# A change to a kernel

A Trainium2 kernel in Tile for eight cores. Each change is traced through the code before it is run; then its result is given, and at the end why.

## The inputs

From the reference program:

~~~python
kernel_name = 'mk_macaron_d1_jaxref_r4_77af8a'
~~~

The reference program's inputs, by name, type and shape, before any split over the cores:

~~~text
L0_attn_hidden_states: bfloat16 [8, 512, 256]
L0_attn_Wq: bfloat16 [256, 256]
L0_attn_bq: bfloat16 [256]
L0_attn_Wk: bfloat16 [256, 256]
L0_attn_bk: bfloat16 [256]
L0_attn_Wv: bfloat16 [256, 256]
L0_attn_bv: bfloat16 [256]
L0_attn_Wo: bfloat16 [256, 256]
L0_attn_bo: bfloat16 [256]
L0_attn_pos_bias: bfloat16 [16, 128, 128]
L0_ffn_macro_w: bfloat16 [256, 4]
L0_ffn_micro_w: bfloat16 [4, 256, 2]
L0_ffn_gate_w: bfloat16 [8, 256, 512]
L0_ffn_up_w: bfloat16 [8, 256, 512]
L0_ffn_down_w: bfloat16 [8, 512, 256]
~~~

## The kernel

This version passes the check below. Parts that the changes do not touch are left out, as marked.

~~~python
import concourse.bass as bass
import concourse.tile as tile
from concourse import mybir
from concourse.libnrt import PhysicalAddress, logical_to_physical_core_id
from concourse.replica_groups import get_dma_mask_from_physical
BF = mybir.dt.bfloat16
F16 = mybir.dt.float16
F32 = mybir.dt.float32
I32 = mybir.dt.int32
ALU = mybir.AluOpType
ACT = mybir.ActivationFunctionType
AX = mybir.AxisListType.X
# ... lines 13 to 16 left out
def kernel(tc, ins, outs):
    nc = tc.nc
    V, S, G, T = nc.vector, nc.scalar, nc.gpsimd, nc.tensor
# ... lines 20 to 26 left out
    ):
        xb = [cp.tile([128, 2, 256], BF, name=f"xb{h}") for h in range(2)]
        xr = x_in.rearrange("(t p) d -> p t d", p=128)
        nc.sync.dma_start(out=xb[0][:], in_=xr[:, 0:2, :])
        wma = cp.tile([128, 2, 4], BF, name="wma")
        nc.scalar.dma_start(out=wma[:], in_=W["ffn_macro_w"].rearrange("(k p) g -> p k g", p=128))
        wmi = cp.tile([128, 8, 2], BF, name="wmi")
# ... lines 34 to 36 left out
        gw = [[cp.tile([128, 2, 512], BF, name=f"gw{g}{e}") for e in range(2)] for g in range(4)]
        uw = [[cp.tile([128, 2, 512], BF, name=f"uw{g}{e}") for e in range(2)] for g in range(4)]
        dw = [[cp.tile([128, 4, 256], BF, name=f"dw{g}{e}") for e in range(2)] for g in range(4)]
        for g in range(4):
            for e in range(2):
                nc.sync.dma_start(out=gw[g][e][:], in_=W["ffn_gate_w"][2 * g + e].rearrange("(k p) f -> p k f", p=128))
                nc.sync.dma_start(out=uw[g][e][:], in_=W["ffn_up_w"][2 * g + e].rearrange("(k p) f -> p k f", p=128))
                nc.sync.dma_start(out=dw[g][e][:], in_=W["ffn_down_w"][2 * g + e].rearrange("(k p) d -> p k d", p=128))
        wq = cp.tile([128, 2, 256], BF, name="wq")
        wk = cp.tile([128, 2, 256], BF, name="wk")
        wv = cp.tile([128, 2, 256], BF, name="wv")
        wo = cp.tile([128, 2, 256], BF, name="wo")
        for t, n in ((wq, "attn_Wq"), (wk, "attn_Wk"), (wv, "attn_Wv"), (wo, "attn_Wo")):
            nc.sync.dma_start(out=t[:], in_=W[n].rearrange("(k p) d -> p k d", p=128))
        bvec_b = cp.tile([128, 3, 2], BF, name="bvec_b")
        for i, n in enumerate(("attn_bq", "attn_bk", "attn_bv")):
            nc.sync.dma_start(out=bvec_b[:, i, :], in_=W[n].rearrange("(k p) -> p k", p=128))
        bo_b = cp.tile([128, 256], BF, name="bo_b")
        nc.sync.dma_start(out=bo_b[:], in_=W["attn_bo"][None, :].broadcast_to([128, 256]))
        bias_b = cp.tile([128, 16, 128], BF, name="bias_b")
        nc.sync.dma_start(out=bias_b[:], in_=W["attn_pos_bias"].rearrange("h q k -> q h k"))
        ops = []
# ... lines 59 to 90 stand in the diff
        ENG = {"V": V, "S": S, "G": G, "PE": T, "Q": nc.sync}
        mode = {"now": False}
        turn = iter(range(100000))
        class Res:
            def __init__(self, kind):
                self.kind, self.frees, self.tile = kind, 0, None
                self.slot = next(turn) % 2
        class Op:
            pass
        def op(eng, dur, fn, deps=(), alloc=(), free=(), after=()):
            o = Op()
            o.cand = [(e, d) for e, d in zip(eng, dur)] if isinstance(eng, (list, tuple)) else [(eng, dur)]
            o.fn, o.deps, o.after = fn, [d for d in deps if d is not None], list(after)
            o.alloc = [alloc] if isinstance(alloc, Res) else list(alloc)
            o.free = [free] if isinstance(free, Res) else list(free)
            for r in o.free:
                r.frees += 1
            o.end = None
            o.idx = len(ops)
            if mode["now"]:
                if fn:
                    o.eng, o.end = o.cand[0][0], 0.0
                    fn(ENG[o.eng])
                return o
            ops.append(o)
            return o
# ... lines 117 to 120 left out
        def run_order():
            avail = {k: [(0.0, i) for i in range(n)] for k, n in slots.items()}
            free_at = {"PE": 1.0, "V": 1.0, "S": 1.0, "G": 2.9, "Q": 1.0}
            order = []
            for token in ORDER:
                o, e = ops[int(token[:-1])], {"P": "PE"}.get(token[-1], token[-1])
                assert all(d.end is not None for d in o.deps + o.after)
                t = max([free_at[e]] + [d.end + LAT[d.eng] for d in o.deps] + [min(avail[r.kind])[0] for r in o.alloc])
                o.eng, o.end = e, t + dict(o.cand)[e]
                free_at[e] = o.end
                for r in o.alloc:
# ... lines 132 to 134 left out
                for r in o.free:
                    r.frees -= 1
                    r.last = max(getattr(r, "last", 0.0), o.end)
                    if r.frees == 0:
                        avail[r.kind].append((r.last + 0.2, r.slot))
                order.append(o)
# ... lines 141 to 150 left out
        def pair(r):
            r.tile = pp.tile([128, 2, 512], F32, name=f"pair{r.slot}", bufs=1, offset=4096 * r.slot)
            return r.tile
# ... lines 154 to 162 left out
        S.activation(out=warm[:], in_=warm[:], func=ACT.Silu)
        onesb = cp.tile([128, 128], BF, name="onesb")
# ... lines 165 to 167 left out
        identb = cp.tile([128, 128], BF, name="identb")
        G.affine_select(out=identb[:], in_=onesb[:], pattern=[[1, 128]], compare_op=ALU.is_equal, fill=0.0, base=0, channel_multiplier=-1)
# ... lines 170 to 172 left out
        G.affine_select(out=tri16[:], in_=onesb[:], pattern=[[1, 128]], compare_op=ALU.is_gt, fill=0.0, base=0, channel_multiplier=-1)
# ... lines 174 to 186 left out
        G.tensor_copy(ident16[:], identb[:])
# ... lines 188 to 190 left out
        V.tensor_scalar(out=par_i[:], in0=par_i[:], scalar1=4, scalar2=1, op0=ALU.logical_shift_right, op1=ALU.bitwise_and)
# ... lines 192 to 196 left out
        def f_setup(_):
# ... lines 198 to 204 left out
            G.tensor_copy(ident32[:], identb[:])
# ... lines 206 to 211 left out
        tt = 4.6
        for g in range(4):
            for e in range(2):
                for dst in (aG, aU, aD):
                    tt += 0.794
                    dst[g, e] = arrival(tt)
        aW = arrival(tt + 2.0)
        aB = arrival(tt + 5.2)
# ... lines 220 to 222 left out
        def router_mm(out, xT_k, k, start, stop):
            T.matmul(out[:, 0:4], lhsT=xT_k, rhs=wma[:, k, :], start=start, stop=stop, skip_group_check=True)
            T.matmul(out[:, 4:12].rearrange("p (g e) -> p g e", e=2), lhsT=xT_k, rhs=wmi_k[:, k], start=False, stop=stop, skip_group_check=True)
        rcs = Res("bank")
        def f_cs(_):
            b = bank(rcs)
            for k in range(2):
                T.matmul(b[:, 0:4], lhsT=onesb[:], rhs=wma[:, k, :], start=(k == 0), stop=(k == 1), skip_group_check=True)
            for k in range(2):
                T.matmul(b[:, 4:12].rearrange("p (g e) -> p g e", e=2), lhsT=onesb[:], rhs=wmi_k[:, k], start=(k == 0), stop=(k == 1), skip_group_check=True)
        o_cs = op("PE", 0.11, f_cs, [aR], alloc=rcs)
        o_ncs = op("V", 0.08, lambda e: V.tensor_scalar(out=ncs[:], in0=rcs.tile[:, 0:12], scalar1=-1.0, scalar2=None, op0=ALU.mult), [o_cs], free=rcs)
# ... lines 235 to 244 left out
            o = op("G", 0.16, lambda _: G.tensor_scalar(out=var[:].unsqueeze(2), in0=mv[:, :, 1:2], scalar1=1e-5, scalar2=None, op0=ALU.add), deps)
            o = op("G", 0.66, lambda _: G.tensor_tensor(out=rstd[:], in0=var[:], in1=mhalf[:], op=ALU.pow), [o])
            return rstd, o
        def normalise(out16, xt, mv, rstd, deps, eng):
            res = []
            for t in range(2):
                def f(e, t=t):
                    e.tensor_scalar(out=out16[:, t, :], in0=xt[:, t, :], scalar1=mv[:, t, 0:1], scalar2=rstd[:, t:t + 1], op0=ALU.subtract, op1=ALU.mult)
                res.append(op(eng, [{"V": 0.31, "G": 1.2}[x] for x in eng], f, deps))
            return res
        def logits_b16(xt, lg, mv, dx, dst):
            r1, r2 = Res("bank"), Res("bank")
            def f(e):
                tv = bank(r1)[:].bitcast(BF)
                for t in range(2):
                    for k in range(2):
                        T.transpose(tv[:, (2 * t + k) * 128:(2 * t + k + 1) * 128], xt[:, t, k * 128:(k + 1) * 128], identb[:])
            o = op("PE", 0.43, f, [dx], alloc=r1)
            xT = new([128, 4, 128], BF, "xT")
            o = op("S", 0.48, lambda e: S.copy(xT[:].rearrange("p a b -> p (a b)"), r1.tile[:].bitcast(BF)[:, 0:512]), [o], free=r1)
# ... lines 265 to 269 left out
            o = op("PE", 0.22, f2, [o, aR], alloc=r2)
            def f3(e):
                for t in range(2):
                    V.scalar_tensor_tensor(out=lg[:, t, :], in0=ncs[:], scalar=mv[:, t, 0:1], in1=r2.tile[:, t * 12:(t + 1) * 12], op0=ALU.mult, op1=ALU.add)
            return op("V", 0.29, f3, [o, o_ncs] + dst, free=r2)
        def logits_f32(xt, t, lg, mv, dx, dst):
            r1, r2 = Res("bank"), Res("bank")
            def f(e):
                b = bank(r1)
                for k in range(2):
                    T.transpose(b[:, k * 128:(k + 1) * 128], xt[:, t, k * 128:(k + 1) * 128], ident32[:])
            o = op("PE", 0.6, f, [dx], alloc=r1)
            hi = new([128, 2, 128], F16, "hi")
            lo = new([128, 2, 128], F16, "lo")
            oh = op("S", 0.3, lambda e: S.copy(hi[:].rearrange("p a b -> p (a b)"), r1.tile[:, 0:256]), [o], free=r1)
            ol = op("V", 0.33, lambda e: V.tensor_tensor(out=lo[:].rearrange("p a b -> p (a b)"), in0=r1.tile[:, 0:256], in1=hi[:].rearrange("p a b -> p (a b)"), op=ALU.subtract), [oh], free=r1)
# ... lines 286 to 291 left out
            return op("V", 0.15, lambda e: V.scalar_tensor_tensor(out=lg[:, t, :], in0=ncs[:], scalar=mv[:, t, 0:1], in1=r2.tile[:, 0:12], op0=ALU.mult, op1=ALU.add), [o] + dst, free=r2)
# ... lines 293 to 304 left out
        def route(xt, lg, mv, C, dlg, dst, xeng):
            NS = 4 * C
# ... lines 307 to 316 left out
            P = new([128, 2, NS], F16, "P")
            xg = st.xg = new([128, 2, NS], F16, "xg")
            o_mx = op("V", 0.08, lambda e: V.tensor_reduce(out=mx[:], in_=lg[:, :, 0:4], axis=AX, op=ALU.max), dlg)
            def f(e):
                for t in range(2):
                    V.scalar_tensor_tensor(out=ge[:, t, :], in0=lg[:, t, 0:4], scalar=mx[:, t, :], in1=pw[:], op0=ALU.is_ge, op1=ALU.mult)
            o = op("V", 0.27, f, [o_mx])
            o = op("V", 0.08, lambda e: V.tensor_reduce(out=gm[:], in_=ge[:], axis=AX, op=ALU.max), [o])
            o_oh = op("V", 0.08, lambda e: V.tensor_tensor(out=oh[:], in0=ge[:], in1=gm[:].broadcast_to([128, 2, 4]), op=ALU.is_equal), [o])
            r = Res("bank")
            def f(e):
                b = bank(r)
                T.matmul(b[:, 0:8], lhsT=ones16[0:1, :], rhs=base[C][:], start=True, stop=False, skip_group_check=True)
                T.matmul(b[:, 0:8], lhsT=tri16[:], rhs=oh[:].rearrange("p a b -> p (a b)"), start=False, stop=False, skip_group_check=True)
                T.matmul(b[:, 4:8], lhsT=ones16[:], rhs=oh[:, 0, :], start=False, stop=True, skip_group_check=True)
                for t in range(2):
                    T.matmul(b[:, 8:12], lhsT=ones16[:], rhs=oh[:, t, :], start=(t == 0), stop=(t == 1), skip_group_check=True)
            o = op("PE", 0.16, f, [o_oh], alloc=r)
            def f(e):
                for t in range(2):
                    V.scalar_tensor_tensor(out=junk[:, t, :], in0=r.tile[:, 4 * t:4 * t + 4], scalar=1.0, in1=oh[:, t, :], op0=ALU.mult, op1=ALU.mult, accum_out=slot[:, t, :])
            o_sl = op("V", 0.16, f, [o], free=r)
            st.o_cm = op("V", 0.08, lambda e: V.tensor_reduce(out=cmax[:, st.n:st.n + 1], in_=r.tile[:, 8:12], axis=AX, op=ALU.max), [o], free=r)
# ... lines 340 to 343 left out
                o_P.append(op("V", 0.23, lambda e, t=t: V.tensor_scalar(out=P[:, t, :], in0=iota16[:, 0:NS], scalar1=slot[:, t, :], scalar2=None, op0=ALU.is_equal), [o_sl]))
# ... lines 345 to 347 left out
                def f(e, k=k, rg=rg):
                    b = bank(rg)
                    for t in range(2):
                        T.matmul(b[:, 0:NS], lhsT=xn[:, t, k * 128:(k + 1) * 128], rhs=P[:, t, :], start=(t == 0), stop=(t == 1))
                o = op("PE", mmt(2, NS), f, o_xn + o_P, alloc=rg)
                st.o_xg.append(op(["V", "S"], [0.46, 0.38], lambda e, k=k, rg=rg: copy(e, xg[:, k, :], rg.tile[:, 0:NS]), [o], free=rg))
            dgs = new([128, 2, 128], F16, "dgs")
            srow = new([128, 256], F16, "srow")
            o_dg = [op(["V", "G"], [0.165, 0.575], lambda e, t=t: e.tensor_scalar(out=dgs[:, t, :], in0=ident16[:], scalar1=slot[:, t, :], scalar2=None, op0=ALU.mult), [o_sl]) for t in range(2)]
            rp = Res("bank")
            def f(e):
                T.matmul(bank(rp)[:, 0:256], lhsT=ones16[:], rhs=dgs[:].rearrange("p t q -> p (t q)"), start=True, stop=True)
            o = op("PE", 0.135, f, o_dg, alloc=rp)
            o = op(["S", "V"], [0.27, 0.33], lambda e: copy(e, srow[:], rp.tile[:, 0:256]), [o], free=rp)
            Pt = st.Pt = new([128, 4, 256], F16, "Pt")
            def f(e):
                for g in range(4):
                    e.tensor_scalar(out=Pt[0:C, g, :], in0=srow[0:C, :], scalar1=sid[C][0:C, g:g + 1], scalar2=None, op0=ALU.is_equal)
# ... lines 366 to 371 left out
            w1 = op("G", 0.13, lambda e: G.tensor_copy(s3[:, :, 0:1], mx[:]), [o_mx])
            def f(e):
                for t in range(2):
                    G.tensor_tensor(out=m4[:, t], in0=lg[:, t, 4:12].rearrange("p (g e) -> p e g", e=2), in1=oh[:, t, :].unsqueeze(1).broadcast_to([128, 2, 4]), op=ALU.mult)
            w2 = op("G", 0.32, f, [o_oh])
            w2 = op("V", 0.085, lambda e: V.tensor_reduce(out=s3[:, :, 1:3], in_=m4[:], axis=AX, op=ALU.add), [w2])
            w2 = op("G", 0.15, lambda e: G.tensor_tensor(out=s3[:], in0=s3[:], in1=rstd[:].unsqueeze(2).broadcast_to([128, 2, 3]), op=ALU.mult), [w1, w2, o_r])
            w2 = op("S", 0.1, lambda e: S.activation(out=sg[:], in_=s3[:], func=ACT.Tanh, scale=0.5), [w2])
            w2 = op("G", 0.16, lambda e: G.tensor_scalar(out=sg[:], in0=sg[:], scalar1=0.5, scalar2=0.5, op0=ALU.mult, op1=ALU.add), [w2])
            def f(e):
                G.tensor_scalar(out=den[:, :, 0:1], in0=sg[:, :, 0:1], scalar1=1e-9, scalar2=None, op0=ALU.add)
                G.tensor_tensor(out=den[:, :, 1:2], in0=sg[:, :, 1:2], in1=sg[:, :, 2:3], op=ALU.add)
                G.tensor_scalar(out=den[:, :, 1:2], in0=den[:, :, 1:2], scalar1=1e-9, scalar2=None, op0=ALU.add)
            w2 = op("G", 0.6, f, [w2])
            w2 = op("G", 0.98, lambda e: G.tensor_tensor(out=den[:], in0=den[:], in1=mone[:], op=ALU.pow), [w2])
            def f(e):
                G.tensor_tensor(out=wm[:], in0=sg[:, :, 0:1], in1=den[:, :, 0:1], op=ALU.mult)
                G.tensor_tensor(out=wm[:], in0=wm[:], in1=den[:, :, 1:2], op=ALU.mult)
                G.tensor_scalar(out=wm[:], in0=wm[:], scalar1=0.5, scalar2=None, op0=ALU.mult)
                G.tensor_tensor(out=we[:], in0=sg[:, :, 1:3], in1=wm[:].broadcast_to([128, 2, 2]), op=ALU.mult)
            w2 = op("G", 1.0, f, [w2])
            rw = Res("bank")
            def f(e):
                b = bank(rw)
                for g in range(4):
                    for t in range(2):
                        T.matmul(b[0:C, 2 * g:2 * g + 2], lhsT=P[:, t, g * C:(g + 1) * C], rhs=we[:, t, :], start=(t == 0), stop=(t == 1))
            o = op("PE", 0.35, f, [w2] + o_P, alloc=rw)
            wsl = st.wsl = new([128, 8], F32, "wsl")
            st.o_wsl = op("V", 0.075, lambda e: V.tensor_copy(wsl[0:C, :], rw.tile[0:C, 0:8]), [o], free=rw)
            return st
        def experts(st, g, racc, deps=()):
# ... lines 404 to 442 left out
            def fy(_):
                yt["y"] = hp.tile([128, 256], F16, name="y")
                V.scalar_tensor_tensor(out=yt["y"][0:C, :], in0=ry.tile[0:C, 256:512], scalar=st.wsl[0:C, 2 * g + 1:2 * g + 2], in1=yt["y0"][0:C, :], op0=ALU.mult, op1=ALU.add)
            o = op("S", 0.36, fy0, dn + [st.o_wsl], alloc=ryt)
            o = op("V", 0.4, fy, [o], free=ry)
            def fc(_):
                if racc.tile is None:
                    accb(racc)
                for t in range(2):
                    T.matmul(racc.tile[:, t * 256:(t + 1) * 256], lhsT=st.Pt[0:C, g, t * 128:(t + 1) * 128], rhs=yt["y"][0:C, :], start=(g == 0 and t == 0), stop=(g == 3), skip_group_check=True)
            oc = op("PE", mmt(2, 256), fc, [o, st.o_Pt, getattr(racc, "lastop", None)], alloc=[racc] if g == 0 else [], free=ryt)
# ... lines 454 to 456 left out
        q16 = cp.tile([128, 2, 512], F16, name="q16")
        kz = [cp.tile([128, 2, 512], F16, name=f"kz{i}") for i in range(2)]
# ... lines 459 to 462 left out
        outb = [[cp.tile([128, 256], BF, name=f"outb{h}{t}") for t in range(2)] for h in range(2)]
        every = [[cp.tile([128, 8, 256], BF, name=f"every{h}{t}") for t in range(2)] for h in range(2)]
# ... lines 465 to 470 left out
        bvrep = cp.tile([128, 2, 128], BF, name="bvrep")
        st1 = []
        for hf in range(2):
# ... lines 474 to 477 left out
            st1.append(route(xb[hf], lg, mv, C1, [dl], ds, ["V"] if hf == 0 else ["G"]))
        def f_bias_consts(_):
            G.tensor_copy(bvec[:], bvec_b[:])
            G.tensor_scalar(out=bq4[:], in0=bvec[:, 0, :], scalar1=0.25, scalar2=None, op0=ALU.mult)
            for i in range(2):
                G.tensor_tensor(out=bke[:, i, :], in0=bvec[:, 1, :], in1=em[:, i:i + 1].broadcast_to([128, 2]), op=ALU.mult)
# ... lines 484 to 486 left out
        rbo = Res("bank")
# ... lines 488 to 491 left out
        o_bo = op("PE", 0.27, f_bo, [o_bc], alloc=rbo)
        o_bo = op("V", 0.33, lambda e: V.tensor_tensor(out=boT[:], in0=rbo.tile[:, 0:256], in1=bo_b[:], op=ALU.add), [o_bo], free=rbo)
        racc1 = [Res("acc") for _ in range(2)]
# ... lines 495 to 498 left out
        def residual1(hf, oc):
            res = []
            for t in range(2):
                res.append(op("V", 0.33, lambda e, t=t: V.tensor_tensor(out=x1[hf][:, t, :], in0=xb[hf][:, t, :], in1=racc1[hf].tile[:, t * 256:(t + 1) * 256], op=ALU.add), [oc], free=racc1[hf]))
            o_x1[hf] = res
        def kz_copy(e, out, in_, c, i):
            if e is S:
                S.activation(out=out, in_=in_, func=ACT.Identity, bias=bke[:, i, c:c + 1], scale=em[:, i:i + 1])
            else:
                V.tensor_scalar(out=out, in0=in_, scalar1=bvec[:, 1, c:c + 1], scalar2=em[:, i:i + 1], op0=ALU.add, op1=ALU.mult)
        def attn_proj(hf):
# ... lines 510 to 515 left out
            for t in range(2):
                o_xn.append(op(["V", "G"], [0.27, 0.9], lambda e, t=t: e.tensor_scalar(out=xn2[:, t, :], in0=x1[hf][:, t, :], scalar1=mv[:, t, 0:1], scalar2=None, op0=ALU.subtract), [ds[t]]))
                o_dg.append(op("V", 0.165, lambda e, t=t: e.tensor_scalar(out=dg[:, t, :], in0=ident16[:], scalar1=rstd[:, t:t + 1], scalar2=None, op0=ALU.mult), [o_r]))
            o_x1b[hf] = op("G", 1.2, lambda e: G.tensor_tensor(out=x1[hf][:], in0=x1[hf][:], in1=boT[:].unsqueeze(1).broadcast_to([128, 2, 256]), op=ALU.add), o_xn + [o_bo])
            tok = slice(hf * 256, hf * 256 + 256)
            rt = Res("bank")
            def f(e):
                b = bank(rt)
                for k in range(2):
                    for t in range(2):
                        T.matmul(b[:, k * 256 + t * 128:k * 256 + (t + 1) * 128], lhsT=xn2[:, t, k * 128:(k + 1) * 128], rhs=dg[:, t, :], start=True, stop=True, skip_group_check=True)
            o = op("PE", 0.3, f, o_xn + o_dg, alloc=rt)
            o_xT = op(["S", "V"], [0.5, 0.6], lambda e: copy(e, xnT[:, :, tok], rt.tile[:].rearrange("p (k t) -> p k t", k=2)), [o], free=rt)
            o_qk[hf] = []
            for c in range(2):
                rq = Res("bank")
                def f(e, c=c, rq=rq):
                    b = bank(rq)
                    for k in range(2):
                        T.matmul(b[:, 0:256], lhsT=wq[:, k, c * 128:(c + 1) * 128], rhs=xnT[:, k, tok], start=(k == 0), stop=(k == 1))
                    for k in range(2):
                        T.matmul(b[:, 256:512], lhsT=wk[:, k, c * 128:(c + 1) * 128], rhs=xnT[:, k, tok], start=(k == 0), stop=(k == 1))
                o = op("PE", mmt(4, 256), f, [o_xT, aW], alloc=rq)
                def f(e, c=c, rq=rq):
                    if e is S:
                        S.activation(out=q16[:, c, tok], in_=rq.tile[:, 0:256], func=ACT.Identity, bias=bq4[:, c:c + 1], scale=0.25)
                    else:
                        V.tensor_scalar(out=q16[:, c, tok], in0=rq.tile[:, 0:256], scalar1=bvec[:, 0, c:c + 1], scalar2=0.25, op0=ALU.add, op1=ALU.mult)
                    for i in range(2):
                        kz_copy(e, kz[i][:, c, tok], rq.tile[:, 256:512], c, i)
                o_qk[hf].append(op("S" if c == 0 else "V", 1.27 if c == 0 else 1.3, f, [o, o_bc], free=rq))
            for w in ((0, 2) if hf == 0 else (4, 6)):
                rv = Res("bank")
                def f(e, w=w, rv=rv):
                    b = bank(rv)
                    for k in range(2):
                        T.matmul(b[:, 0:256], lhsT=xnT[:, k, 64 * w:64 * w + 128], rhs=wv[:, k, :], start=(k == 0), stop=(k == 1))
                o = op("PE", 0.35, f, [o_xT, aW], alloc=rv)
                o_vw[w] = op(["S", "V"], [0.27, 0.33], lambda e, w=w, rv=rv: copy(e, vw[w][:, :, 0:16], rv.tile[:, 0:256].rearrange("p (h d) -> p h d", d=16)), [o], free=rv)
            for w in ((1,) if hf == 0 else (3, 5)):
                for lo in range(2):
                    def f(e, w=w, lo=lo):
                        e.dma_start(out=vw[w][64 * lo:64 * lo + 64, :, 0:16], in_=vw[w - 1 + 2 * lo][64 - 64 * lo:128 - 64 * lo, :, 0:16])
                    o_vh[w, lo] = op("Q", 0.4, f, [o_vw[w - 1 + 2 * lo]])
        wc = cp.tile([128, 2, 12], F32, name="wc")
        wch = cp.tile([128, 2, 2, 12], F16, name="wch")
        woT = cp.tile([128, 2, 256], BF, name="woT")
# ... lines 563 to 565 left out
        def f_wc(_):
            G.tensor_scalar(out=ncm[:], in0=ncs[:], scalar1=1.0 / 256, scalar2=None, op0=ALU.mult)
# ... lines 568 to 573 left out
        rwt, rww = Res("bank"), Res("bank")
        def f_wot(_):
            tv = bank(rwt)[:].bitcast(BF)
            for c in range(2):
                for j in range(2):
                    T.transpose(tv[:, j * 256 + c * 128:j * 256 + (c + 1) * 128], wo[:, c, j * 128:(j + 1) * 128], identb[:])
        o = op("PE", 0.27, f_wot, [aW], alloc=rwt)
        o = op("V", 0.4, lambda e: V.tensor_copy(woT[:].rearrange("p j d -> p (j d)"), rwt.tile[:].bitcast(BF)[:, 0:512]), [o], free=rwt)
        def f_wow(_):
            b = bank(rww)
            for c in range(2):
                for j in range(2):
                    for i in range(2):
                        T.matmul(b[:, c * 12:(c + 1) * 12], lhsT=woT[:, j, c * 128:(c + 1) * 128], rhs=wch[:, i, j, :], start=(j == 0 and i == 0), stop=(j == 1 and i == 1), skip_group_check=True)
        o = op("PE", 0.19, f_wow, [o, o_wc], alloc=rww)
        o = op("V", 0.08, lambda e: V.tensor_copy(wow32[:].rearrange("p c n -> p (c n)"), rww.tile[:, 0:24]), [o], free=rww)
# ... lines 590 to 595 left out
        def logits_x1(t):
            xt = x1[t // 2][:, t % 2, :]
            r1, r2 = Res("bank"), Res("bank")
            hi, lo = (new([128, 2, 128], F16, n) for n in ("hi", "lo"))
            def f(e):
                b = bank(r1)
                for k in range(2):
                    T.transpose(b[:, k * 128:(k + 1) * 128], xt[:, k * 128:(k + 1) * 128], ident32[:])
            o = op("PE", 0.28, f, [o_x1b[t // 2]], alloc=r1)
            oh = op("V", 0.33, lambda e: V.tensor_copy(hi[:].rearrange("p a b -> p (a b)"), r1.tile[:, 0:256]), [o], free=r1)
            ol = op("V", 0.33, lambda e: V.tensor_tensor(out=lo[:].rearrange("p a b -> p (a b)"), in0=r1.tile[:, 0:256], in1=hi[:].rearrange("p a b -> p (a b)"), op=ALU.subtract), [oh], free=r1)
# ... lines 607 to 611 left out
            o = op("PE", 0.2, f2, [oh, ol, o_wc], alloc=r2)
            o_lg1[t] = op("V", 0.08, lambda e: V.tensor_copy(lg1[t][:], r2.tile[:, 0:12]), [o], free=r2)
# ... lines 614 to 621 left out
        o_te = op("S", 1.35, lambda e: S.activation(out=warm[:], in_=warm[:], func=ACT.Exp), after=silu1)
        rden = cp.tile([128, 7, 16, 1], F32, name="rden")
        exps = []
        chain_b, chain_v = [], []
        on_t, o_on, r_on = {}, {}, {}
        def window(w):
            tok = slice(64 * w, 64 * w + 128)
            ro = Res("acc")
            pvs = []
            dq = o_qk[0] if w <= 2 else (o_qk[0] + o_qk[1] if w == 3 else o_qk[1])
            for j2 in range(2):
                rs, rpe = Res("pair"), Res("pe")
                tt = {}
                def f(e, j2=j2, rs=rs):
                    s_ps = pair(rs)
                    for jj in range(2):
# ... lines 638 to 657 stand in the diff
                    for jj in range(2):
                        for ci in range(4):
                            h = 8 * (ci // 2) + 2 * (2 * j2 + jj) + ci % 2
                            T.matmul(ro.tile[:, h * 17:(h + 1) * 17], lhsT=tt["pe"][:, jj, ci, :], rhs=vw[w][:, h, :], start=True, stop=True, skip_group_check=True)
                pvs.append(op("PE", 0.2, f, ([oe, o_vw[w]] if w % 2 == 0 else [oe, o_vh[w, 0], o_vh[w, 1]]) + pvs, alloc=[ro] if j2 == 0 else [], free=rpe, after=chain_v[-1:]))
                chain_v.append(pvs[-1])
            def f(e):
                V.reciprocal(out=rden[:, w], in_=ro.tile[:, 0:272].rearrange("p (h d) -> p h d", d=17)[:, :, 16:17])
            o = op("V", 0.17, f, pvs)
            r_on[w] = Res("on")
            def f(e):
                on_t[w] = hp.tile([128, 16, 16], F16, name="on")
                V.scalar_tensor_tensor(out=on_t[w][:], in0=ro.tile[:, 0:272].rearrange("p (h d) -> p h d", d=17)[:, :, 0:16], scalar=rcnt[:, w:w + 1], in1=rden[:, w].broadcast_to([128, 16, 16]), op0=ALU.mult, op1=ALU.mult)
            o_on[w] = op("V", 0.4, f, [o], alloc=r_on[w], free=ro)
        o_x2 = {}
        def merge(t):
            rc, rw = Res("bank"), Res("bank")
            ws = [w for w in (2 * t - 1, 2 * t, 2 * t + 1) if 0 <= w <= 6]
            def f(e):
                b_ps = bank(rc)
                for c in range(2):
                    for b in range(2):
                        i = 2 * t + b
                        terms = [(i - 1, 64)] if i > 0 else []
                        terms += [(i, 0)] if i < 7 else []
                        o = c * 128 + b * 64
                        for n, (m, lo) in enumerate(terms):
                            T.matmul(b_ps[:, o:o + 64], lhsT=on_t[m][:].rearrange("p h d -> p (h d)")[:, c * 128:(c + 1) * 128], rhs=ident16[:, lo:lo + 64], start=(n == 0), stop=(n == len(terms) - 1), skip_group_check=True)
            o = op("PE", 0.31, f, [o_on[w] for w in ws], alloc=rc, free=[r_on[w] for w in ws])
            o = op(["S", "V"], [0.27, 0.33], lambda e: copy(e, ctxT[:, :, t * 128:(t + 1) * 128], rc.tile[:, 0:256].rearrange("p (c q) -> p c q", c=2)), [o], free=rc)
            def f(e):
                b = bank(rw)
                for c in range(2):
                    for i in range(2):
                        T.matmul(b[:, 256:268], lhsT=ctxT[:, c, t * 128:(t + 1) * 128], rhs=wow[:, i, c, :], start=(c == 0 and i == 0), stop=(c == 1 and i == 1), skip_group_check=True)
                for c in range(2):
                    T.matmul(b[:, 0:256], lhsT=ctxT[:, c, t * 128:(t + 1) * 128], rhs=wo[:, c, :], start=(c == 0), stop=(c == 1), skip_group_check=True)
            o = op("PE", mmt(2, 256) + 0.12, f, [o, o_wow], alloc=rw)
            if not mode["now"]:
                o_lg2[t] = op("V", 0.08, lambda e: V.tensor_tensor(out=lg2[t // 2][:, t % 2, :], in0=lg1[t][:], in1=rw.tile[:, 256:268], op=ALU.add), [o, o_lg1[t]], free=rw)
            o_x2[t] = op("V", 0.33, lambda e: V.tensor_tensor(out=x2[t // 2][:, t % 2, :], in0=x1[t // 2][:, t % 2, :], in1=rw.tile[:, 0:256], op=ALU.add), [o, o_x1b[t // 2]], free=rw)
        lg2 = [new([128, 2, 12], F32, "lg") for _ in range(2)]
        mv2 = [new([128, 2, 2], F32, "mv") for _ in range(2)]
        o_lg2, o_st2 = {}, {}
        def tile2(t):
            hf, t_ = t // 2, t % 2
            o_st2[t] = stats(x2[hf][:, t_, :], mv2[hf], t_, [o_x2[t]])
            if mode["now"]:
                logits_f32(x2[hf], t_, lg2[hf], mv2[hf], o_x2[t], [o_st2[t]])
# ... lines 707 to 712 stand in the diff
        logits_x1(0)
        merge(0)
        tile2(0)
        window(2)
        window(3)
        logits_x1(1)
        merge(1)
        tile2(1)
        route2(0)
        window(4)
        window(5)
        logits_x1(2)
        merge(2)
        tile2(2)
        window(6)
        logits_x1(3)
        merge(3)
        tile2(3)
        route2(1)
        o_ts = op("S", 1.38, lambda e: S.activation(out=warm[:], in_=warm[:], func=ACT.Silu), after=exps)
        for hf in range(2):
            racc = Res("acc")
            for g in range(4):
                _, oc = experts(st2[hf], g, racc, [o_ts])
# ... lines 737 to 743 stand in the diff
        flag8 = cp.tile([128, 8, 1], F32, name="flag8")
        flag_i = cp.tile([128, 1], I32, name="flag_i")
# ... lines 746 to 754 stand in the diff
        k2 = op("V", 0.08, lambda e: V.tensor_tensor(out=fl[:, 0:4], in0=cmax[:], in1=caps[:], op=ALU.is_gt), [st.o_cm for st in routes])
        o = op("V", 0.08, lambda e: V.tensor_reduce(out=flag[:], in_=fl[:], axis=AX, op=ALU.max), [k1, k2])
        o.half = 0
        r_warm = Res("acc")
        def f_warm(e):
            if r_warm.tile is None:
                accb(r_warm)
            T.matmul(r_warm.tile[:, 0:128], lhsT=onesb[:], rhs=onesb[:], start=True, stop=True)
        warmed = []
        for i in range(NWARM):
            warmed.append(op("PE", 0.1, f_warm, [arrival(1.0 + 0.1 * i)], after=warmed[-1:]))
        for o in ops:
            if any(r.kind == "acc" for r in o.alloc):
                o.after.append(warmed[-1])
        ET = mybir.EngineType
        with tc.manual_schedule(engines={ET.PE, ET.Activation, ET.DVE, ET.Pool}):
# ... lines 771 to 810 left out
        def dense_ffn(xt, res, hf, lgs, mvs, ds):
# ... lines 812 to 814 left out
            b = bank(Res("bank"))
# ... lines 816 to 824 left out
            for g in range(4):
                for e in range(2):
                    gp, up = pair(Res("pair")), pair(Res("pair"))
# ... lines 828 to 834 left out
                    V.tensor_tensor(out=h[:].rearrange("p (b f) t -> p b (f t)", b=2), in0=a[:].rearrange("p (b f) t -> p b (f t)", b=2), in1=up[:], op=ALU.mult)
                    y = bank(Res("bank"))
                    for t in range(2):
                        for f in range(4):
                            T.matmul(y[:, t * 256:(t + 1) * 256], lhsT=h[:, f, t * 128:(t + 1) * 128], rhs=dw[g][e][:, f, :], start=(f == 0), stop=(f == 3), skip_group_check=True)
                    for t in range(2):
                        V.scalar_tensor_tensor(out=res[:, t, :], in0=y[:, t * 256:(t + 1) * 256], scalar=w8[:, t, g, e:e + 1], in1=res[:, t, :], op0=ALU.mult, op1=ALU.add)
        def routing_weights(lg, rstd):
# ... lines 843 to 849 left out
            V.tensor_reduce(out=mx[:], in_=lg[:, :, 0:4], axis=AX, op=ALU.max)
            for t in range(2):
                V.scalar_tensor_tensor(out=ge[:, t, :], in0=lg[:, t, 0:4], scalar=mx[:, t, :], in1=pw[:], op0=ALU.is_ge, op1=ALU.mult)
            V.tensor_reduce(out=gm[:], in_=ge[:], axis=AX, op=ALU.max)
            V.tensor_tensor(out=oh[:], in0=ge[:], in1=gm[:].broadcast_to([128, 2, 4]), op=ALU.is_equal)
            V.tensor_copy(s3[:, :, 0:1], mx[:])
            for t in range(2):
                V.tensor_tensor(out=m4[:, t], in0=lg[:, t, 4:12].rearrange("p (g e) -> p e g", e=2), in1=oh[:, t, :].unsqueeze(1).broadcast_to([128, 2, 4]), op=ALU.mult)
            V.tensor_reduce(out=s3[:, :, 1:3], in_=m4[:], axis=AX, op=ALU.add)
            V.tensor_tensor(out=s3[:], in0=s3[:], in1=rstd[:].unsqueeze(2).broadcast_to([128, 2, 3]), op=ALU.mult)
            S.activation(out=sg[:], in_=s3[:], func=ACT.Tanh, scale=0.5)
            V.tensor_scalar(out=sg[:], in0=sg[:], scalar1=0.5, scalar2=0.5, op0=ALU.mult, op1=ALU.add)
# ... lines 862 to 864 left out
            V.scalar_tensor_tensor(out=mx[:], in0=sg[:, :, 0:1], scalar=0.5, in1=den[:, :, 0:1], op0=ALU.mult, op1=ALU.mult)
            V.tensor_tensor(out=mx[:], in0=mx[:], in1=den[:, :, 1:2], op=ALU.mult)
            V.tensor_tensor(out=we[:], in0=sg[:, :, 1:3], in1=mx[:].broadcast_to([128, 2, 2]), op=ALU.mult)
            for t in range(2):
                V.tensor_tensor(out=w8[:, t], in0=oh[:, t, :].unsqueeze(2).broadcast_to([128, 4, 2]), in1=we[:, t, :].unsqueeze(1).broadcast_to([128, 4, 2]), op=ALU.mult)
            return oh, w8, we
        def safe_window(w):
            tok = slice(64 * w, 64 * w + 128)
            o_ps = accb(Res("acc"))
            for j in range(4):
                r = slice(32 * j, 32 * j + 32)
                s_ps = bank(Res("bank"))
                for ci in range(4):
                    c, i = ci // 2, ci % 2
                    T.matmul(s_ps[:, ci * 128:(ci + 1) * 128], lhsT=identb[:], rhs=bias_b[:, 8 * c + 2 * j + i, :], start=(ci == 0), stop=False, skip_group_check=True)
                for ci in range(4):
                    c, i = ci // 2, ci % 2
                    T.matmul(s_ps[:, ci * 128:(ci + 1) * 128], lhsT=q16[r, c, tok], rhs=kz[i][r, c, tok], start=False, stop=(ci == 3), skip_group_check=True)
                nm = hp.tile([128, 4, 1], F32, name="nm")
                V.tensor_reduce(out=nm[:], in_=s_ps[:].rearrange("p (h k) -> p h k", h=4), axis=AX, op=ALU.max)
                V.tensor_scalar(out=nm[:], in0=nm[:], scalar1=-1.0, scalar2=None, op0=ALU.mult)
                p = hp.tile([128, 4, 128], F16, name="a")
                for ci in range(4):
                    S.activation(out=p[:, ci, :], in_=s_ps[:, ci * 128:(ci + 1) * 128], func=ACT.Exp, bias=nm[:, ci, :])
                t_ps = bank(Res("bank"))
                tv = t_ps[:].bitcast(F16)
                for ci in range(4):
                    T.transpose(tv[:, ci * 128:(ci + 1) * 128], p[:, ci, :], ident16[:])
                pt = hp.tile([128, 4, 128], F16, name="h")
                V.tensor_copy(pt[:].rearrange("p h q -> p (h q)"), tv[:, 0:512])
                for ci in range(4):
                    h = 8 * (ci // 2) + 2 * j + ci % 2
                    T.matmul(o_ps[:, h * 17:(h + 1) * 17], lhsT=pt[:, ci, :], rhs=vw[w][:, h, :], start=True, stop=True, skip_group_check=True)
            ov = o_ps[:, 0:272].rearrange("p (h d) -> p h d", d=17)
            V.reciprocal(out=rden[:, w], in_=ov[:, :, 16:17])
            on_t[w] = hp.tile([128, 16, 16], F16, name="on")
            V.scalar_tensor_tensor(out=on_t[w][:], in0=ov[:, :, 0:16], scalar=rcnt[:, w:w + 1], in1=rden[:, w].broadcast_to([128, 16, 16]), op0=ALU.mult, op1=ALU.mult)
# ... lines 902 to 929 left out
~~~

## The check

Each version is built for the chip and then run in the instruction-level simulator with its race detector on. The run must end, and the outputs must be finite and agree with the reference within bounds. A version can fail by a data race, a semaphore race, a deadlock, NaN or inf, wrong values, a read of memory that it has not written, or a refusal by the build. The simulator fills memory that was never written with NaN and refuses most reads of bytes that still belong to an earlier tile. Tile gives a tile its slot at its first write; tiles of one tag take their slots in the order in which the code first writes them, while other ready work may be reordered; a deadlock over slots is found when the kernel is built.

## Change 1, to the kernel above

~~~diff
--- before.py
+++ after.py
@@ -59,32 +59,33 @@
         FFN1_ORDER = ((0, 0), (0, 1), (0, 2), (0, 3), (1, 0), (1, 1), (1, 2), (1, 3))
         NWARM = 60
         ORDER = """
-            595P 597P 599P 601P 603P 605P 607P 609P 611P 613P 615P 43V 44V 617P 619P 621P 623P 625P 45P 46S 41V 42V 56G 57G
-            82V 627P 629P 631P 633P 635P 637P 639P 641P 643P 29P 47P 645P 647P 649P 651P 653P 655P 657P 659P 661P 663P 665P 30V
-            86P 32G 87S 667P 669P 671P 673P 675P 677P 679P 84V 48V 83V 85V 97G 98G 49V 50V 51V 52V 53P 58V 59V 72G
-            681P 683P 685P 71G 687P 689P 691P 88P 693P 695P 697P 699P 54V 73V 74G 55V 60V 75S 61V 64P 65S 701P 89V 62P
-            100G 63S 703P 705P 707P 709P 711P 66V 90V 76G 713P 91V 92V 93V 99G 94P 135P 140P 95V 137S 102V 77G 78G 79G
-            101V 96V 112G 136P 67V 138V 141P 68P 142S 69S 103P 148P 143V 104V 105P 106V 150S 149P 151V 113G 153P 114V 155S 70G
-            80P 81V 139P 154P 212P 144P 145S 156V 146V 152P 108V 161P 213P 214S 215V 162P 163S 164V 157P 158S 159V 115G 217P 107G
-            109P 166P 218P 167P 116S 117G 118G 219S 220V 165P 168S 174P 176S 147P 175P 169V 170P 160P 225P 177V 119G 120G 171S 172V
-            110S 179P 129G 226P 180P 178P 173P 121P 124G 111G 181S 182V 227S 183P 184S 228V 230P 238P 232S 122V 185V 130P 231P 125G
-            131V 186P 216P 233V 187V 188V 191V 189V 239P 240S 221P 229P 192V 190V 222S 223V 193G 194G 243P 245S 234P 235S 241V 197V
-            132P 133V 244P 198V 236V 251P 196V 253S 126P 127V 195G 246V 252P 254V 242P 200P 201S 199G 247P 248S 256P 258S 224P 204P
-            237P 266S 249V 257P 202P 203S 205V 292P 255P 250P 259V 260P 208P 293P 209V 296P 206P 261S 262V 263P 297P 265V 264V 211Q
-            294S 269V 302P 207S 295P 312P 298S 303P 288Q 306P 304S 267V 270V 344P 268V 307P 308S 299P 313V 273V 314V 315P 324P 271G
-            275V 272G 34G 276V 210Q 274V 316V 40G 278P 279S 325P 328P 345V 346V 347P 348V 280P 282P 326S 281S 305P 329P 300V 301V
-            283V 309P 334P 310V 330S 284P 285S 289Q 327P 335P 277G 431P 432V 433V 338P 331P 336S 311V 409P 339P 389P 340S 332V 333V
-            134G 286P 337P 287S 390P 410V 391S 341P 393P 317P 318S 411V 394P 342V 343V 349P 350S 319P 395S 321V 322V 399P 351P 353V
-            323V 320V 290Q 400P 352V 392P 401S 403P 396P 354V 356V 355V 404P 405S 36G 363G 364G 357V 358V 359V 421P 434P 435V 366V
-            360P 361V 367V 368V 422P 362V 425P 291Q 402P 365G 426P 397V 423S 398V 371P 372V 369P 370V 406P 407V 424P 412P 374G 413V
-            379G 380V 408V 427S 476S 428P 378G 477P 482P 381G 382S 478P 479S 429V 430V 480V 373G 375P 383G 484S 384G 385G 414P 415S
-            483P 485V 376S 490P 492S 586V 436P 386G 585V 491P 493V 416P 417V 437S 438P 495P 503P 377G 418V 439V 443V 465G 440V 444V
-            497S 496P 445V 446V 466G 387P 388V 481P 498V 505S 419V 447P 448V 441V 420V 449V 454V 442V 504P 506V 508P 486P 494P 450G
-            451G 453G 510S 487S 460G 488V 509P 499P 500S 511V 587G 452V 516P 521P 517P 588G 589G 489P 455V 456P 501V 518S 523S 519V
-            457S 458P 522P 524V 459S 467V 468G 469S 507P 470G 531P 533S 512P 520P 513S 536P 538S 532P 514V 461G 534V 537P 539V 471G
-            590P 591V 592V 502P 525P 526S 544P 515P 545P 462P 546S 549P 527V 528P 547V 463V 550P 551S 552V 557P 559S 472G 473G 474P
-            558P 593V 562P 530V 464V 475V 535P 563P 540P 548P 564S 565V 560V 541S 542V 570P 575P 572S 553P 554S 571P 561P 529V 555V
-            573V 576P 566P 574P 543P 577S 578V 579P 556P 567S 568V 580S 581V 569P 38G 582P 584V 583V
+            41V 43V 602P 604P 606P 45P 608P 610P 32G 29P 44V 42V 82V 46S 47P 30V 48V 49V 612P 614P 616P 618P 620P 622P
+            624P 50V 626P 628P 630P 632P 634P 636P 638P 640P 642P 644P 646P 648P 650P 652P 654P 656P 51V 52V 53P 86P 54V 658P
+            56G 57G 58V 59V 71G 660P 662P 664P 666P 668P 670P 672P 674P 676P 678P 680P 682P 87S 88P 55V 684P 686P 688P 72G
+            690P 692P 694P 84V 73V 85V 74G 75S 83V 97G 696P 67V 98G 76G 100G 66V 61V 60V 62P 89V 698P 64P 700P 702P
+            90V 91V 704P 706P 65V 63S 135P 92V 93V 94P 96V 112G 95V 101V 136P 140P 141P 102V 708P 710P 712P 142S 99G 103P
+            105P 137S 77G 143V 78G 106S 714P 716P 138V 718P 720P 104S 148P 113G 114V 115G 150S 68P 69S 153P 155S 79G 149P 151V
+            80P 81V 70V 139P 144P 145S 146V 161P 163S 154P 156V 162P 164V 152P 212P 217P 214S 213P 215V 107G 218P 157P 108V 219S
+            220V 158S 147P 109P 110S 166P 168S 174P 176S 167P 159V 169V 116S 175P 165P 177V 225P 170P 171S 178P 227S 172V 124G 179P
+            180P 181S 117G 118G 119G 182V 183P 120G 121P 593V 226P 160P 125G 122V 230P 231P 228V 173P 184S 185V 111V 216P 130P 131V
+            232S 233V 186P 187V 188V 238P 189V 221P 129G 191V 190V 229P 222S 239P 223V 192V 193G 240S 241V 243P 245S 234P 197V 244P
+            132P 133V 235S 236V 194G 196V 198V 251P 253S 126P 252P 127V 242P 195G 200P 246V 254V 247P 248S 256P 258S 224P 257P 201V
+            204P 594G 249V 266S 237P 267P 202P 259V 268S 269P 205V 255P 203S 296P 270S 260P 261S 199G 250P 208P 209S 297P 298S 300P
+            206P 207S 262V 263P 265V 264V 301P 211Q 302S 134G 306P 307S 40G 348P 273V 271V 299P 316P 310P 311S 274V 272V 303P 328P
+            317V 275G 210Q 279V 276G 329S 318V 277V 280V 292Q 278V 319P 320V 349V 282P 283S 308G 304V 332P 350V 351P 286P 333S 312V
+            352V 284P 285S 281G 330V 309P 313P 287V 288P 289S 334G 293Q 338P 339S 314V 342P 305V 315V 435P 436V 437V 34G 331P 340V
+            343S 344V 393P 394S 395G 335P 413P 414V 336V 290P 291S 341P 345P 321P 322S 397P 403P 415V 398S 399G 323P 346V 337V 347V
+            353P 294Q 324V 354S 325V 326V 327V 407P 355P 356V 404S 438P 357V 360V 358V 361V 359V 367G 368G 369G 439V 396P 362V 405V
+            363V 408S 409V 425P 426S 429P 400P 364P 365V 370V 378G 295Q 382G 406P 371V 372V 410P 430S 480S 373P 374S 366V 383G 401V
+            377V 375P 376S 427V 402V 416P 384V 385G 428P 481P 483S 431V 411V 412V 417V 432P 433V 379P 36G 482P 484V 486P 386S 380S
+            434V 418P 488S 419V 487P 387G 388G 389G 390G 489V 494P 496S 440P 441S 381G 495P 497V 420P 421V 422V 442P 444V 443V 499P
+            501S 507P 423V 391P 447V 448V 449V 590V 392V 485P 450V 500P 502V 509S 508P 445V 451P 453V 452V 446V 424V 454G 490P 455G
+            512P 514S 469G 457G 491S 510V 498P 513P 503P 599V 459V 458V 520P 492V 493P 515V 592G 456V 504S 505V 522S 589V 521P 523V
+            525P 527S 462P 463S 38G 460P 461V 526P 528V 464G 465V 511P 535P 470G 516P 524P 536P 517S 471V 472G 473S 540P 506P 541P
+            537S 538V 518V 542S 591G 529P 530S 543V 595G 466P 467S 548P 553P 519P 531V 550S 555S 549P 551V 474G 475G 554P 556V 596G
+            532P 476G 477G 478P 597P 479V 561P 566P 468V 539P 567P 568S 598V 600V 544P 552P 562P 557P 545S 569V 563S 533V 574P 576S
+            546V 564V 558S 579P 534V 565P 559V 581S 575P 580P 570P 571S 577V 578P 582V 547P 572V 583P 584S 585V 560P 573P 586P 588V
+            587V
         """.split()
         slots = {"pair": 2, "bank": 2, "acc": 2, "a": 4, "h": 4, "pe": 4, "pm": 4, "y": 4, "on": 4}
         LAT = {"PE": 0.2, "V": 0.17, "S": 0.16, "G": 0.12, "D": 0.0, "Q": 2.0}
@@ -638,20 +639,30 @@
                         for ci in range(4):
                             hd = 8 * (ci // 2) + 2 * (2 * j2 + jj) + ci % 2
                             T.matmul(s_ps[:, jj, ci * 128:(ci + 1) * 128], lhsT=bias_b[:, hd, :], rhs=identb[:], start=(ci == 0), stop=False, skip_group_check=True)
-                o = op("PE", 0.54, f, [aB], alloc=rs, after=(dq if w in (0, 3) else []) + chain_b[-1:])
-                chain_b.append(o)
-                def f(e, j2=j2, rs=rs):
+                fold = (w, j2) in FOLD
+                if not fold:
+                    o = op("PE", 0.54, f, [aB], alloc=rs, after=(dq if w in (0, 3) else []) + chain_b[-1:])
+                    chain_b.append(o)
+                def f(e, j2=j2, rs=rs, fold=fold):
+                    if fold:
+                        pair(rs)
                     for ci in range(4):
                         c, i = ci // 2, ci % 2
                         for jj in range(2):
                             r = slice(32 * (2 * j2 + jj), 32 * (2 * j2 + jj) + 32)
-                            T.matmul(rs.tile[:, jj, ci * 128:(ci + 1) * 128], lhsT=kz[i][r, c, tok], rhs=q16[r, c, tok], start=False, stop=(ci == 3), skip_group_check=True)
-                o = op("PE", 0.35, f, dq + [o])
+                            T.matmul(rs.tile[:, jj, ci * 128:(ci + 1) * 128], lhsT=kz[i][r, c, tok], rhs=q16[r, c, tok], start=fold, stop=(fold or ci == 3), skip_group_check=True)
+                if fold:
+                    o = op("PE", 0.35, f, dq, alloc=rs, after=chain_b[-1:])
+                    chain_b.append(o)
+                else:
+                    o = op("PE", 0.35, f, dq + [o])
                 def f(e, rs=rs, tt=tt):
                     tt["pe"] = hp.tile([128, 2, 4, 128], BF, name="pe")
                     S.activation(out=tt["pe"][:].rearrange("p j c q -> p (j c q)"), in_=rs.tile[:].rearrange("p a b -> p (a b)"), func=ACT.Exp)
                 oe = op("S", 0.905, f, [o, o_te], alloc=rpe, free=rs)
                 exps.append(oe)
+                if fold:
+                    oe = op(["V", "G"], [0.6, 2.4], lambda e, j2=j2, tt=tt: e.tensor_tensor(out=tt["pe"][:].rearrange("p j c q -> p (j c q)"), in0=tt["pe"][:].rearrange("p j c q -> p (j c q)"), in1=ebias[:, j2], op=ALU.mult), [oe, o_eb[j2]])
                 def f(e, j2=j2, tt=tt):
                     if j2 == 0:
                         accb(ro)
@@ -707,6 +718,20 @@
         st2 = []
         def route2(hf):
             st2.append(route(x2[hf], lg2[hf], mv2[hf], C2, [o_lg2[2 * hf], o_lg2[2 * hf + 1]], [o_st2[2 * hf], o_st2[2 * hf + 1]], ["V", "G"]))
+        FOLD = ((1,0),(1,1),(2,0),(2,1),(3,0),(3,1),(4,0),(4,1),(5,0),(5,1),(6,0),(6,1))
+        ebias = cp.tile([128, 2, 1024], BF, name="ebias")
+        o_eb = []
+        for j2 in range(2):
+            rb = Res("pair")
+            def f(e, j2=j2, rb=rb):
+                tv = pair(rb)[:, 0, :].bitcast(BF)
+                for jj in range(2):
+                    for ci in range(4):
+                        hd = 8 * (ci // 2) + 2 * (2 * j2 + jj) + ci % 2
+                        T.transpose(tv[:, (4 * jj + ci) * 128:(4 * jj + ci + 1) * 128], bias_b[:, hd, :], identb[:])
+            o = op("PE", 0.54, f, [aB], alloc=rb, after=[o_te] + o_eb[-1:])
+            o_eb.append(op("S", 0.905, lambda e, j2=j2, rb=rb: S.activation(out=ebias[:, j2], in_=rb.tile[:, 0, :].bitcast(BF), func=ACT.Exp), [o, o_te], free=rb))
+            exps.append(o_eb[-1])
         attn_proj(1)
         window(0)
         window(1)
@@ -737,7 +762,7 @@
             for t in range(2):
                 o = op("V", 0.33, lambda e, t=t, hf=hf, racc=racc: V.tensor_tensor(out=outb[hf][t][:], in0=x2[hf][:, t, :], in1=racc.tile[:, t * 256:(t + 1) * 256], op=ALU.add), [oc], free=racc)
                 o.half = hf
-        sm = cp.tile([128, 2], F32, name="sm")
+        sm = cp.tile([128, 3], F32, name="sm")
         okp = cp.tile([128, 1], F16, name="okp")
         fl = cp.tile([128, 5], F32, name="fl")
         flag = cp.tile([128, 1], F32, name="flag")
@@ -746,9 +771,12 @@
         rall = rden[:].rearrange("p w h o -> p (w h o)")
         k1 = op("V", 0.2, lambda e: V.tensor_reduce(out=sm[:, 0:1], in_=rall, axis=AX, op=ALU.max), list(o_on.values()))
         k2 = op("V", 0.2, lambda e: V.tensor_reduce(out=sm[:, 1:2], in_=rall, axis=AX, op=ALU.min), list(o_on.values()))
-        k1 = op("G", 0.18, lambda e: G.tensor_scalar(out=sm[:, 0:1], in0=sm[:, 0:1], scalar1=1e30, scalar2=None, op0=ALU.is_le), [k1])
+        k1 = op("G", 0.18, lambda e: G.tensor_scalar(out=sm[:, 0:1], in0=sm[:, 0:1], scalar1=1e15, scalar2=None, op0=ALU.is_le), [k1])
         k2 = op("G", 0.18, lambda e: G.tensor_scalar(out=sm[:, 1:2], in0=sm[:, 1:2], scalar1=1e-30, scalar2=None, op0=ALU.is_ge), [k2])
-        k1 = op("G", 0.15, lambda e: G.tensor_tensor(out=okp[:], in0=sm[:, 0:1], in1=sm[:, 1:2], op=ALU.mult), [k1, k2])
+        k3 = op("V", 2.2, lambda e: V.tensor_reduce(out=sm[:, 2:3], in_=bias_b[:], axis=mybir.AxisListType.XY, op=ALU.max, apply_absolute_value=True), [aB])
+        k3 = op("G", 0.18, lambda e: G.tensor_scalar(out=sm[:, 2:3], in0=sm[:, 2:3], scalar1=18.0, scalar2=None, op0=ALU.is_le), [k3])
+        k1 = op("G", 0.15, lambda e: G.tensor_tensor(out=sm[:, 0:1], in0=sm[:, 0:1], in1=sm[:, 1:2], op=ALU.mult), [k1, k2])
+        k1 = op("G", 0.15, lambda e: G.tensor_tensor(out=okp[:], in0=sm[:, 0:1], in1=sm[:, 2:3], op=ALU.mult), [k1, k3])
         rk = Res("bank")
         k1 = op("PE", 0.03, lambda e: T.matmul(bank(rk)[:, 0:1], lhsT=ones16[:], rhs=okp[:], start=True, stop=True), [k1], alloc=rk)
         k1 = op("V", 0.08, lambda e: V.tensor_scalar(out=fl[:, 4:5], in0=rk.tile[:, 0:1], scalar1=127.5, scalar2=None, op0=ALU.is_lt), [k1], free=rk)
~~~

### Trace

1. Hunks, in order.
 - ORDER: new token list; 60 warm-up matmuls move from 595..713 to 602..720.
 - `window`: for (w, j2) in FOLD the bias matmul op goes. The q·k matmuls allocate the pair and use start=True, and a V/G multiply of `tt["pe"]` by `ebias[:, j2]` follows the Exp.
 - After `route2`: `FOLD`, `ebias` [128,2,1024] BF, and per j2 one PE op of 8 transposes into a "pair" tile plus one ACT Exp.
 - `sm` widens from 2 to 3 columns.
 - Guard: limit 1e30 becomes 1e15; a reduce of |bias_b|, a compare with 18.0 and a second product are added.

2. Does the op count agree with ORDER? A normal half window has bias, qk, exp, pv; a folded one has qk, exp, multiply, pv. Both have four. Added are 4 ebias ops and 3 guard ops, 7 in all. The first warm op moves 595 to 602, with its arrival op before it, and 720 is the sixtieth. The counts agree.

3. Do the ids and engine letters fit? `o_te` is 266S in both lists. The ebias ops are then 267P, 268S, 269P, 270S. The listing has "266S 237P 267P 202P 259V 268S 269P", later 270S. 267 needs `o_te` first; 269 needs `o_eb[-1:]`, which is 268. Both hold. attn_proj(1) shifts by 4 (the Q tokens go from 288..291 to 292..295).

4. Window 0 is not folded: 296P 297P 298S 299P, 300P 301P 302S 303P, 304V 305V. Window 1: 306P, 307S, 308G, 309P; 310P, 311S, 312V, 313P; 314V, 315V. The list has "306P 307S", 308G after them, then 309P, and 310P 311S, 312V, 313P. Window 2 begins at 328: 328P 329S 330V 331P, 332P 333S 334G 335P. Window 4: 393P 394S 395G 396P, 397P 398S 399G 400P. Last, window 6: 425P 426S 427V 428P, 429P 430S 431V 432P 433V 434V. Every multiply has a V or G letter, as its candidates allow, and stands between its exp and its pv. The chain `after=chain_b[-1:]` (296, 300, 306, 310, 328, 332, 338, 342, 393, 397, 403, 407, 425, 429) is kept. `o_ts` is 480S, after 430S. The assertion on `o.deps + o.after` finds its ends there.

5. Guard ids: 589V, 590V, 591G, 592G, 593V, 594G, 595G, 596G, 597P, 598V, 599V, 600V. 590V stands after 434V; 591G after 589V; 595G after 591G and 592G; 596G after 595G and 594G; 597P and 598V follow; 600V comes after 599V. Consistent. 593V stands early and waits only for the bias DMA on `nc.sync`, issued up front with no dependence on V, so V cannot be held for ever.

6. Could pair slots run out? From 267 on: 267 takes one and 268S frees it; 269P and 296P hold both until 270S and 298S; 300P is freed by 302S, then 306P by 307S, 310P by 311S. At most two are held. Whether the first-stage experts still hold both at 267P rests on omitted lines of `experts`.

7. "pe" has 4 slots. After 298S, 302S, 307S three are held; 299P frees one before 311S, and 303P frees another. 329S and 333S bring 307, 311, 329, 333 to four; 309P and 313P release two before 339S. 343S makes four (329, 333, 339, 343); 331P precedes 394S, and 335P precedes 398S. The multiply writes an existing tile in place and takes no slot, so first writes stay in ACT order.

8. Is the transpose layout right? Old bias: lhsT=bias_b (q on partitions, k free) and rhs=identity give out[k, q] = bias[q, k]. The transpose of `bias_b[:, hd, :]` gives the same [k, q]. Column (4*jj+ci)*128 matches `p (j c q)` of pe, with the same `hd`. For j2=1, jj=1, ci=3: hd = 8+2*3+1 = 15, column 7*128 = 896, ending at 1024. Eight blocks of 256 bytes are 2048 bytes: bank 0 of the pair exactly. The Exp reads `rb.tile[:, 0, :].bitcast(BF)`, 1024 elements, all written. The PSUM page of the Trainium skill says a 2-byte transpose writes pairs into aligned words and lands properly for unit step and even runs that start on a 4-byte boundary; these qualify.

9. Does start=True on every qk matmul lose data? Four ci matmuls share bank jj. The skill's PSUM page says such a start clears only bits, over the bank and quadrants, and leaves unwritten bytes. Each matmul is a complete K=32 product in its own 128 columns with no later addition, so earlier columns survive. Rows: jj=0 uses row tile 32*(2*j2), jj=1 the next, each with its own bank, since the pair is [128,2,512] F32. No two row tiles meet in one bank. All 1024 columns are written before the Exp reads them.

10. Order between the multiply and its neighbours: it reads and writes pe after ACT wrote it, and PE reads it afterwards with `oe` rebound to the multiply. `exps.append(oe)` comes before the rebinding, so `o_ts` still follows only ACT work. Tile records these accesses and supplies the waits, GpSimd's included. `ebias` is written by 268/270 before 308 and 312.

11. Names: `FOLD` and `o_eb` are assigned before `window(0)` runs; the nested function reads them late. Default arguments bind `tt`, `j2`, `rb`, `fold` for the deferred calls.

12. Operands: the multiply is all SBUF bf16, legal on V and G. The reduce takes [128,16,128] over XY to [128,1] F32. `apply_absolute_value=True` is an unseen builder argument; nothing printed contradicts it. The G ops touch only SBUF. ebias adds 4096 bytes per partition; the full total cannot be formed.

13. Values: exp(s)*exp(b) equals exp(s+b); two extra bf16 roundings add about 0.2 to 0.4 percent random error per weight, averaged over up to 128 keys. Could a near tie in the second routing flip? Weights were already bf16, so exposure grows modestly. A masked bias such as -1e9 trips the 18.0 test, making okp 0 and the flag 1, leading to the safe path, which adds `bias_b` before its maximum. Unmasked, exp(±18) fits bf16.

14. Weighing: no fault follows from the printed lines. The riskiest new access is the pe multiply between ACT and PE, closed by the dependency list `[oe, o_eb[j2]]` and the pv's `oe`. Residual risks are rounding near routing ties and the unseen slot state at 267P. The forecast is a pass.

Verdict before the run: it passes the check (chance of passing: 84 in 100).

### Result

The version passed the check.

## Why change 1 passed

A near version read memory that it had not written, or went out of bounds:

~~~text
concourse.bass_interp.WorkerFailure: Worker process crashed during simulation: 1 (exit code 1), 2 (exit code 1), 3 (exit code 1), 4 (exit code 1), 5 (exit code 1), 6 (exit code 1), 7 (exit code 1), 8 (exit code 1)
Worker 1 raised RuntimeError: Attempt to read data for sbuf tensor esum_327 (id: 170) accessed memory that's partially uninitialized
(The other workers' errors are in this exception's `raised`, and on stderr.)
~~~

From that version to this one (the hunks that bear on the fault; one other is left out):

~~~diff
--- before.py
+++ after.py
@@ -659,5 +659,5 @@
                 def f(e, rs=rs, tt=tt):
                     tt["pe"] = hp.tile([128, 2, 4, 128], BF, name="pe")
-                    S.activation(out=tt["pe"][:].rearrange("p j c q -> p (j c q)"), in_=rs.tile[:].rearrange("p a b -> p (a b)"), func=ACT.Exp, accum_out=esum[:, 2 * w + j2:2 * w + j2 + 1])
+                    S.activation(out=tt["pe"][:].rearrange("p j c q -> p (j c q)"), in_=rs.tile[:].rearrange("p a b -> p (a b)"), func=ACT.Exp)
                 oe = op("S", 0.905, f, [o, o_te], alloc=rpe, free=rs)
                 exps.append(oe)
@@ -721,5 +721,4 @@
         FOLD = ((1,0),(1,1),(2,0),(2,1),(3,0),(3,1),(4,0),(4,1),(5,0),(5,1),(6,0),(6,1))
         ebias = cp.tile([128, 2, 1024], BF, name="ebias")
-        esum = cp.tile([128, 16], F32, name="esum")
         o_eb = []
         for j2 in range(2):
@@ -732,5 +731,5 @@
                         T.transpose(tv[:, (4 * jj + ci) * 128:(4 * jj + ci + 1) * 128], bias_b[:, hd, :], identb[:])
             o = op("PE", 0.54, f, [aB], alloc=rb, after=[o_te] + o_eb[-1:])
-            o_eb.append(op("S", 0.905, lambda e, j2=j2, rb=rb: S.activation(out=ebias[:, j2], in_=rb.tile[:, 0, :].bitcast(BF), func=ACT.Exp, accum_out=esum[:, 14 + j2:15 + j2]), [o, o_te], free=rb))
+            o_eb.append(op("S", 0.905, lambda e, j2=j2, rb=rb: S.activation(out=ebias[:, j2], in_=rb.tile[:, 0, :].bitcast(BF), func=ACT.Exp), [o, o_te], free=rb))
             exps.append(o_eb[-1])
         attn_proj(1)
@@ -775,6 +774,6 @@
         k1 = op("G", 0.18, lambda e: G.tensor_scalar(out=sm[:, 0:1], in0=sm[:, 0:1], scalar1=1e15, scalar2=None, op0=ALU.is_le), [k1])
         k2 = op("G", 0.18, lambda e: G.tensor_scalar(out=sm[:, 1:2], in0=sm[:, 1:2], scalar1=1e-30, scalar2=None, op0=ALU.is_ge), [k2])
-        k3 = op("V", 0.09, lambda e: V.tensor_reduce(out=sm[:, 2:3], in_=esum[:], axis=AX, op=ALU.max), exps)
-        k3 = op("G", 0.18, lambda e: G.tensor_scalar(out=sm[:, 2:3], in0=sm[:, 2:3], scalar1=1e15, scalar2=None, op0=ALU.is_le), [k3])
+        k3 = op("V", 2.2, lambda e: V.tensor_reduce(out=sm[:, 2:3], in_=bias_b[:], axis=mybir.AxisListType.XY, op=ALU.max, apply_absolute_value=True), [aB])
+        k3 = op("G", 0.18, lambda e: G.tensor_scalar(out=sm[:, 2:3], in0=sm[:, 2:3], scalar1=18.0, scalar2=None, op0=ALU.is_le), [k3])
         k1 = op("G", 0.15, lambda e: G.tensor_tensor(out=sm[:, 0:1], in0=sm[:, 0:1], in1=sm[:, 1:2], op=ALU.mult), [k1, k2])
         k1 = op("G", 0.15, lambda e: G.tensor_tensor(out=okp[:], in0=sm[:, 0:1], in1=sm[:, 2:3], op=ALU.mult), [k1, k3])
~~~

The place where this edit most easily breaks is the binding of loop variables. The closures passed to `op` are stored in `ops` and called after both trips of `for j2 in range(2)`, so a `j2` that is not a default argument reads 1. The rule is Python's late binding, taken from the code. Here each added closure that indexes with `j2` binds it: `def f(e, j2=j2, rs=rs, fold=fold)` for the q·k matmuls, `lambda e, j2=j2, tt=tt:` for the multiply by `ebias[:, j2]`, and `def f(e, j2=j2, rb=rb)` and `lambda e, j2=j2, rb=rb:` for the table. The Exp closure `def f(e, rs=rs, tt=tt)` has no `j2` and needs none.

The near version gave that closure `accum_out=esum[:, 2 * w + j2:2 * w + j2 + 1]`. Since `w` belongs to each `window` call and `j2` was 1, the seven odd columns 1 to 13 were written, each twice. The bound table Exps wrote 14 and 15. The even columns 0 to 12, seven of sixteen, stayed unwritten. The reduce over `in_=esum[:]` is the only read of `esum` in the printed lines, and so the read in "accessed memory that's partially uninitialized"; the message names the tensor only.

The passing version drops `esum` and reduces `bias_b[:]`, filled whole by its DMA, with `[aB]` as dependency. The simulator pass settles nothing about the chip.

The trace in hindsight. The forecast was right. Step 11 decided it: "Default arguments bind `tt`, `j2`, `rb`, `fold` for the deferred calls" holds for every added closure that uses them. Step 7 is false in "343S makes four (329, 333, 339, 343)": the list prints 331P before 343S, so three are held (333, 339, 343), and 394S makes four before 335P frees one. The conclusion on slots stands. The result settles, for this build and the inputs of this run, the doubts left open in steps 6, 12 and 13: pair slots at 267P, `apply_absolute_value=True`, the SBUF total, and rounding near routing ties. Step 6 named its dependence on the omitted lines of `experts`; the safe path of step 13 rests on lines left out as well.

To carry over. When an edit adds a loop index to a closure that is queued and called after the loop, check that the index is a default argument of that very closure, and count which columns the calls then write before a whole-tile read.
